# A change to a kernel

A Trainium2 kernel in raw Bass. Each change is traced through the code before it is run; then its result is given, and at the end why.

## The inputs

From the reference program:

~~~python
kernel_name = 'mk_gnn_preln_d4_gnn_r32_3f9e62'
~~~

The reference program's inputs, by name, type and shape:

~~~text
x: float32 [3125, 64]
src: int32 [53125]
dst: int32 [53125]
edge_attr_32: float32 [53125, 32]
edge_attr_64: float32 [53125, 64]
edge_weight: float32 [53125]
edge_weight_n2: float32 [53125]
L0_gnn_u: float32 [16, 1]
L0_gnn_W1: float32 [97, 128]
L0_gnn_b1: float32 [128]
L0_gnn_W2: float32 [128, 64]
L0_gnn_b2: float32 [64]
L1_gnn_W: float32 [64, 512]
L1_gnn_att_src: float32 [8, 64]
L1_gnn_att_dst: float32 [8, 64]
L1_gnn_bias: float32 [64]
L2_gnn_W1_msg: float32 [192, 64]
L2_gnn_b1_msg: float32 [64]
L2_gnn_W2_msg: float32 [64, 64]
L2_gnn_b2_msg: float32 [64]
L2_gnn_W1_upd: float32 [128, 64]
L2_gnn_b1_upd: float32 [64]
L2_gnn_W2_upd: float32 [64, 64]
L2_gnn_b2_upd: float32 [64]
L3_gnn_W: float32 [64, 64]
L3_gnn_b: float32 [64]
L3_gnn_deg_coeff: float32 [2]
L3_gnn_coeff_param: float32 [3]
L3_gnn_scale_param: float32 [1]
~~~

## The kernel

This version passes the check below. Parts that the changes do not touch are left out, as marked.

~~~python
import concourse.bass as bass
from concourse import mybir
from contextlib import ExitStack
F32 = mybir.dt.float32
BF16 = mybir.dt.bfloat16
I32 = mybir.dt.int32
ALU = mybir.AluOpType
ACT = mybir.ActivationFunctionType
AX = mybir.AxisListType
P = 128
N = 3125
E = 53125
# ... lines 13 to 15 left out
J = 440
L = P * J
SORT_W = 512
SORT_L = P * SORT_W
CP = L // SORT_W
TB = 44
NBLK = J // TB
RING = 2
BIG = 3.4028235e38
KEY_ONE = 1 << 28
D = 64
H = 8
WIN = 16
NWIN = 196
ACC_W = 200
IB = 12
BODIES = 54
ITEMS = IB * BODIES
IBW = 16
RR = 100
# ... lines 36 to 38 left out
AHEAD = 2
SAVED = NBLK - 2
QB = 11
QH = H * QB
# ... lines 43 to 46 left out
FLAT = TB + 1
SETTLE = 10
LAST = ((0, 24), (24, 12), (36, 8))
# ... lines 50 to 52 left out
PAIRS = [(2 * i, min(2, NT - 2 * i)) for i in range((NT + 1) // 2)]
# ... lines 54 to 67 left out
        self.after = sb("after" + name, [P, J])
# ... lines 69 to 79 left out
            self.begin = sb("begin" + name, [P, NT], I32)
# ... lines 81 to 84 left out
        K = Kern()
        K.nc, K.a, K.out = nc, a, out
        K.semaphores, K.gathers = [], []
        def sb(n, s, d=F32):
            return top.enter_context(nc.sbuf_tensor(n, s, d))
        def dram(n, s, d=F32):
            return nc.dram_tensor(n, s, d, kind="Internal").ap()
        K.ident = sb("ident", [P, P])
        K.x = sb("x", [P, NT, D])
        K.hn = sb("hn", [P, NT, D])
        K.by_src = Order("s", sb, dram)
        K.by_dst = Order("d", sb, dram)
        K.meta = sb("meta", [P, J, 2], I32)
        K.st = sb("st", [P, D])
        K.nodes = sb("nodes", [P, J])
        K.keepc = sb("keepc", [CP, SORT_W])
        K.nxc = sb("nxc", [CP, 1])
        K.nmc = sb("nmc", [CP, 2])
        K.node0c = sb("node0c", [CP, 1], I32)
        K.nodec = sb("nodec", [CP, SORT_W])
        K.base = sb("base", [P, J])
        K.co = sb("co", [P, 5])
        K.co_parts = sb("co_parts", [P, 8])
        K.item_out = sb("item_out", [1, BODIES, IBW], I32)
        K.body_w = sb("body_w", [1, BODIES], I32)
        K.item_slot = sb("item_slot", [1, BODIES, IBW], I32)
        K.item_first = sb("item_first", [1, BODIES], I32)
        K.srct = sb("srct", [P, J], I32)
        K.cid = sb("cid", [P, SORT_W], I32)
        K.head_edge, K.head_row = (K.cid[:, SORT_W // 2 + i * AHEAD * TB:SORT_W // 2 + (i + 1) * AHEAD * TB] for i in range(2))
        K.pcol = sb("pcol", [P, 1], I32)
        K.iot = sb("iot", [P, NP])
        K.sums0 = dram("sums0", (L, D))
        K.sums2 = dram("sums2", (L, D))
        K.sums3 = dram("sums3", (L, D))
        K.recd = dram("recd", (P, J, RR), I32)
        K.tabT = dram("tabT", (R_BASE + NP, D))
        K.tabE = dram("tabE", (L, D))
        K.tabS = dram("tabS", (2 * NP, D))
        K.keepd = dram("keep_rows", (CP, SORT_W + 1))
        K.wholed = dram("whole_rows", (2, CP))
        K.headd = dram("head_rows", (CP, H))
        K.pairs = dram("pairs", (SORT_L,), I32)
        K.share = dram("share", (NP,))
        K.tab1 = dram("tab1", (NP, R1))
        K.tab3 = dram("tab3", (NP * R3N // R3, R3))
        K.tab3n = K.tab3.rearrange("a b -> (a b)").rearrange("(n r) -> n r", r=R3N)
        K.g1 = dram("g1", (P, J, D + 1))
# ... lines 133 to 155 left out
                    K.heads = ph.sb("heads", [P, AHEAD, TB, D])
# ... lines 157 to 169 left out
    for n, after in zip(nums, nums[1:] + [-1]):
# ... lines 171 to 175 left out
    K.semaphores = K.rows.sems + K.recent
# ... lines 177 to 202 left out
        self.K, self.nc, self.name, self.st = K, K.nc, name, ExitStack()
# ... lines 204 to 208 left out
    def sb(self, n, s, d=F32):
        return self.st.enter_context(self.nc.sbuf_tensor(f"{self.name}_{n}", s, d))
# ... lines 211 to 225 left out
        self.ranked, self.loaded, ph.K.by_src.indexed = ph.sems("ranked", "loaded", "indexed")
def sort_sources(K):
    nc = K.nc
    W = SORT_W
# ... lines 230 to 238 left out
        loaded, step, turned, copied, done_, stored = ph.sems("loaded", "step", "turned", "copied", "done", "stored")
# ... lines 240 to 334 left out
    ready = None
# ... lines 336 to 385 left out
    m, c, ready, d = turn
# ... lines 387 to 393 left out
    m, c, ready, d = turn
# ... lines 395 to 426 left out
        rows = [ph.ps(f"rows{i}", (P, 3 * 512)).rearrange("p (w j) -> p w j", j=512) for i in range(2)]
        after_p = ph.ps("after_p")
        keyed, loaded, hot, fetched, counted, begun, shifted, stored, blank = ph.sems(
            "keyed", "loaded", "hot", "fetched", "counted", "begun", "shifted", "stored", "blank")
# ... lines 431 to 435 left out
        keep, after, node0, fk, nm = by.keep, by.after, by.node0, by.fk, by.nm
# ... lines 437 to 563 left out
def rounds(engine, body, n=None):
# ... lines 565 to 568 left out
    def __init__(self, ph, width, dt=F32, size=RING, rows=True):
        self.size = size
        self.rows = ph.sb("rows", [P, size, TB, width], dt) if rows else None
# ... lines 572 to 577 left out
def gather_blocks(nc, pool, ring, table, index, ready, last=None, axis=0, ahead=0):
# ... lines 579 to 590 left out
def pieces(ring, last, ahead=0):
# ... lines 592 to 607 left out
def by_entry(t):
    return t.rearrange("p f j -> p j f")
def flat(t):
    return t.rearrange("p f j -> p (f j)")
def collect(K, by, table, nsum, res, pool_ahead=False):
# ... lines 613 to 626 left out
        begun, made, pm, got = ph.sems("begun", "made", "pm", "got")
        K.recent = K.recent + [got]
# ... lines 629 to 696 left out
def node_dense(K, name, feat, F, w1, hid, func, b1, w2, put, w1d=None, pool_ahead=False, send=None, after=None):
# ... lines 698 to 700 left out
    with Phase(K, name) as ph:
# ... lines 702 to 707 left out
        turned, moved, second, used = ph.sems("turned", "moved", "second", "used")
# ... lines 709 to 714 left out
        C = D if two else hid
        with Step(nc, pool_ahead) as block:
# ... lines 717 to 731 left out
            def _(pe):
                for t in range(n_groups + 2):
# ... lines 734 to 757 left out
                    if two and t >= 2:
# ... lines 759 to 762 left out
                        for k in range(groups[u][1]):
                            last = nc.tensor.matmul(pc[u % 2][:, k * C:(k + 1) * C], ht[:, u % 2, k * P:(k + 1) * P], W2[:, :],
# ... lines 765 to 794 left out
        self.K = K
# ... lines 796 to 831 left out
def layer0_finish(K, edges):
    nc = K.nc
    with Phase(K, "l0f") as ph:
# ... lines 835 to 875 left out
        node_dense(K, "l0m", feat, 97, K.a["L0_gnn_W1"], 128, ACT.Relu, K.a["L0_gnn_b1"], K.a["L0_gnn_W2"], put, pool_ahead=True,
                   after=norm.centre)
        norm.finish(K)
def layer1_table(K):
    nc = K.nc
    with Phase(K, "t1") as ph:
        W = ph.sb("W", [D, H, D])
        at = ph.sb("at", [D, 2, H, D])
# ... lines 884 to 919 left out
def src_to_tiles(K):
    nc = K.nc
    with Phase(K, "s2t") as ph:
# ... lines 923 to 928 left out
        turn = ph.ps("turn")
        loaded, ready, turned = ph.sems("loaded", "ready", "turned")
        with Step(nc, True) as block:
# ... lines 932 to 959 left out
            def _(pe):
                pe.wait_ge(ready, 1)
                for g in range(4):
                    last = nc.tensor.transpose(turn[:, g * P:g * P + CP], srcf[:, g * P:(g + 1) * P], K.ident[0:CP, 0:CP])
# ... lines 964 to 983 left out
        bank = [ph.ps(f"bank{i}") for i in range(2)]
# ... lines 985 to 1072 left out
        self.W = ph.sb("W", [P, H, 2 * D])
# ... lines 1074 to 1077 left out
def layer1_tail(K, T):
# ... lines 1079 to 1086 left out
    with Phase(K, "l1f") as ph:
# ... lines 1088 to 1090 left out
        at = [ph.sb(f"at{i}", [P, H, 4, 8, WIN])[:, :, :, :, :] for i in range(2)]
# ... lines 1092 to 1095 left out
        po, back = ph.ps("po"), ph.ps("back")
        pd, pe_ = ([ph.ps(f"{n}{i}") for i in range(2)] for n in "de")
        scaled, turned, moved, headed, kept, returned = ph.sems("scaled", "turned", "moved", "headed", "kept", "returned")
        added, spread, rooted, normed, turned2, moved2 = ph.sems("added", "spread", "rooted", "normed", "turned2", "moved2")
        second, tabled = ph.sems("second", "tabled")
        stored, scattered = ph.sems("stored", "scattered")
        last = NT % 2 and len(PAIRS) - 1
        def wide_of(u):
            return D if u == last else P
        K.tab_stored = [(stored, 48 * len(quads)), (scattered, 16 * NT)]
# ... lines 1106 to 1350 left out
        self.stored, self.shared, self.folded = ph.sems("stored", "shared", "folded")
        self.stores = NBLK - 1 + len(LAST)
def layer2_weights(K, T):
    nc = K.nc
    with Phase(K, "w2") as ph:
        low, W2m, wide, b2m, b2u, more = T.low, T.W2m, T.wide, T.b2m, T.b2u, T.more
        turn = ph.ps("turn")
        prod = ph.ps("prod")
        loaded, turned, blank, laid, made, counted = ph.sems("loaded", "turned", "blank", "laid", "made", "counted")
        with Step(nc, meet=False) as block:
# ... lines 1361 to 1379 left out
            def _(pe):
                pe.wait_ge(loaded, 13 * 16)
                nc.tensor.transpose(turn[0:D, 0:D], W2m[:, :], K.ident[0:D, 0:D]).then_inc(turned, 1)
                pe.wait_ge(laid, 1)
                nc.tensor.matmul(prod[:, 0:D], wide[:, :], low[:, :], start=True, stop=True)
                nc.tensor.matmul(prod[0:2, D:2 * D], T.b2w[:, :], low[:, :], start=True, stop=True).then_inc(made, 1)
                pe.wait_ge(T.folded, 1)
            @block.vector
            def _(dve):
# ... lines 1389 to 1410 left out
                dve.wait_ge(made, 1)
                for i in range(2):
                    own = slice(i * D, (i + 1) * D)
                    v.tensor_copy(T.Wr[own, own], prod[own, 0:D])
                    v.tensor_scalar(T.v[:, own], prod[0:2, D:2 * D], T.half[:, i:i + 1], None, ALU.mult)
                v.drain().then_inc(T.folded, 1)
def layer2_gather(K, T):
    nc = K.nc
    with Phase(K, "l2g") as ph:
# ... lines 1420 to 1423 left out
        mix_banks = ph.ps("mix", (P, 6 * 512))
        pair = ph.ps("pair", (P, 2 * 512))
        turn, own = pair[:, 0:512], pair[:, 512:]
        at = ph.sb("at", [P, 2 * P])
        shared, turned, moved, projected = ph.sems("shared", "turned", "moved", "projected")
        keeps = ph.sb("keeps", [P, D * FLAT])
# ... lines 1430 to 1435 stand in the diff
        blank = ph.sem("blank")
        got, mixed, acted, scanned, packed, kept, trailed = ph.sems(
            "got", "mixed", "acted", "scanned", "packed", "kept", "trailed")
        last = [ph.gather_sem(f"last{i}") for i in range(len(LAST))]
        stored = T.stored
        freed = [ph.sem(f"freed{s}") for s in range(RING)]
        out = K.sums2.rearrange("(p j) d -> p j d", p=P)
        parts = pieces(ring, last, AHEAD)
        def cut(t, n):
            return t[:, 0:D * (n + 1)].rearrange("p (f j) -> p f j", f=D)
        with Step(nc, pool_ahead=True) as block:
            @block.gpsimd
            def _(pool):
# ... lines 1449 to 1453 left out
                def ready(b, s, it):
# ... lines 1455 to 1458 left out
            def _(sp):
# ... lines 1460 to 1464 left out
                for i, (b, c0, n, landed, count) in enumerate(parts):
                    sp.wait_ge(packed, i + 1)
                    sp.dma_start(out[:, b * TB + c0:b * TB + c0 + n, :], sums[:, c0:c0 + n, :]).then_inc(stored, 16)
            @block.tensor
            def _(pe):
                pe.wait_ge(shared, 48)
                for t, (w, n) in enumerate(GROUPS):
                    m, rows = pairs_of((w, n))
                    if t:
                        pe.wait_ge(moved, 2 * t - 1)
# ... lines 1475 to 1477 left out
                    pe.wait_ge(moved, 2 * t + 1)
# ... lines 1479 to 1482 left out
                    nc.tensor.matmul(own[0:rows, 0:m * P], T.Wn[0:rows, 0:rows], at[0:rows, 0:m * P], start=False, stop=True).then_inc(projected, 1)
            @block.scalar
            def _(act):
                def project(t):
                    if t:
# ... lines 1488 to 1490 left out
                        nc.scalar.copy(T.own[0:rows, w * D:w * D + m * P], own[0:rows, 0:m * P]).then_inc(moved, 1)
                    if t < NG:
                        m, rows = pairs_of(GROUPS[t])
                        act.wait_ge(turned, t + 1)
                        nc.scalar.copy(at[0:rows, 0:m * P], turn[0:rows, 0:m * P]).then_inc(moved, 1)
                def mask(t, row, i, done):
                    b, c0, n, landed, count = parts[i]
# ... lines 1498 to 1500 left out
                    nc.scalar.copy(cut(t, n)[:, :, 1:], row[:, js].unsqueeze(1).to_broadcast([P, D, n])).then_inc(done, 1)
                act.wait_ge(blank, 1)
                mask(keeps, K.by_dst.keep, 0, kept)
                for i, (b, c0, n, landed, count) in enumerate(parts):
                    mix = cut(mix_banks, n)
                    mask(afters, K.by_dst.after, i, trailed)
                    act.wait_ge(mixed, i + 1)
                    nc.scalar.activation(mix[:, :, 1:], mix[:, :, 1:], ACT.Silu).then_inc(acted, 1)
# ... lines 1509 to 1513 left out
                    nc.scalar.copy(sums[:, c0:c0 + n, :], by_entry(mix[:, :, 1:])).then_inc(packed, 1)
# ... lines 1515 to 1517 left out
            def _(dve):
# ... lines 1519 to 1522 left out
                v.memset(K.st[:, :], 0.0)
                v.drain().then_inc(blank, 1)
                dve.wait_ge(got, 16)
                v.tensor_copy(q[:, :], first[:, :])
                v.tensor_scalar(begins[:, :], K.by_dst.keep[:, :], -1.0, 1.0, ALU.mult, ALU.add)
                v.drain()
# ... lines 1529 to 1547 stand in the diff
                    v.tensor_tensor_scan(flat(mix), keeps[:, 0:size], flat(mix), 0.0, ALU.mult, ALU.add)
                    v.drain()
# ... lines 1550 to 1555 stand in the diff
                    dve.wait_ge(trailed, i + 1)
                    v.tensor_tensor_scan(flat(mix), afters[:, 0:size], flat(mix), 0.0, ALU.mult, ALU.add)
                    v.drain()
                    v.tensor_copy(K.st[:, :], mix[:, :, n])
                    v.drain().then_inc(scanned, 1)
def layer2_tail(K, T):
    nc = K.nc
    by = K.by_dst
    with Phase(K, "l2t") as ph:
# ... lines 1565 to 1573 left out
        at, both, ht, ft = (ph.sb(n, [P, 2, 2 * P]) for n in ("at", "both", "ht", "ft"))
# ... lines 1575 to 1580 left out
        made, crossed, carry, kept, joined = ph.sems("made", "crossed", "carry", "kept", "joined")
        averaged, turned, moved, first, acted, second = ph.sems("averaged", "turned", "moved", "first", "acted", "second")
        spread, rooted, normed, turned3, moved3, third = ph.sems("spread", "rooted", "normed", "turned3", "moved3", "third")
        added, summed, tabled, stored = ph.sems("added", "summed", "tabled", "stored")
        K.tab3_stored = (stored, NG * 16)
# ... lines 1586 to 1588 left out
        with Step(nc, pool_ahead=True) as block:
# ... lines 1590 to 1603 left out
            def _(pe):
                pe.wait_ge(made, 1)
                nc.tensor.matmul(pc[0][0:D, 0:P], nmb[:, :], K.ident[:, :], start=True, stop=True)
                nc.tensor.transpose(pc[1][0:D, 0:P], K.st[:, :], K.ident[:, :]).then_inc(crossed, 1)
                pe.wait_ge(made, 2)
                nc.tensor.transpose(pc[1][:, P:P + D], shf[:, :], K.ident[0:D, 0:D]).then_inc(crossed, 1)
                pe.wait_ge(made, 3)
# ... lines 1611 to 1619 left out
                def project(t):
# ... lines 1621 to 1623 left out
                    if t >= 2:
                        pe.wait_ge(moved, t - 1)
# ... lines 1626 to 1630 left out
                    pe.wait_ge(moved, t + 1)
# ... lines 1632 to 1651 left out
                pe.wait_ge(moved, NG)
# ... lines 1653 to 1674 left out
            def _(act):
# ... lines 1676 to 1682 left out
                def keep(t):
# ... lines 1684 to 1687 left out
                    nc.scalar.copy(at[0:rows, t % 2, 0:m * P], pa[t % 2][0:rows, 0:m * P]).then_inc(moved, 1)
# ... lines 1689 to 1706 left out
                for t in range(NG + 2):
                    if t < NG:
# ... lines 1709 to 1712 left out
                        nc.scalar.copy(ft[0:rows, t % 2, 0:m * P], pd[t % 2][0:rows, 0:m * P]).then_inc(moved3, 1)
# ... lines 1714 to 1720 left out
            def _(dve):
# ... lines 1722 to 1798 left out
                def table(u):
# ... lines 1800 to 1818 left out
        self.stored, = ph.sems("stored")
        self.stores = NBLK - 1 + len(LAST)
def layer3_gather(K, T):
    nc = K.nc
    C1 = D + 1
    with Phase(K, "l3g") as ph:
# ... lines 1825 to 1827 left out
        prod = ph.sb("prod", [P, TB, D])
        sums, stored = T.sums, T.stored
# ... lines 1830 to 1837 left out
        blank, got, spread, masked, scanned, packed, cut_masked = ph.sems(
            "blank", "got", "spread", "masked", "scanned", "packed", "cut_masked")
        last = [ph.gather_sem(f"last{i}") for i in range(len(LAST))]
# ... lines 1841 to 1847 left out
        with Step(nc, pool_ahead=True) as block:
            @block.gpsimd
            def _(pool):
# ... lines 1851 to 1853 left out
                def ready(b, s, it):
# ... lines 1855 to 1863 left out
            def _(act):
                def mask(t, i, done):
                    b, c0, n, landed, count = parts[i]
# ... lines 1867 to 1869 left out
                def turn_rows(i):
                    b, c0, n, landed, count = parts[i]
# ... lines 1872 to 1894 left out
            def _(dve):
# ... lines 1896 to 1904 left out
                for i, (b, c0, n, landed, count) in enumerate(parts):
# ... lines 1906 to 1908 left out
                    mix = whole[:, 0:D, :]
# ... lines 1910 to 1944 left out
def layer3_tail(K, T):
    nc = K.nc
    by = K.by_src
    with Phase(K, "l3t") as ph:
# ... lines 1949 to 1959 left out
        made, crossed, carry, done, stored = ph.sems("made", "crossed", "carry", "done", "stored")
        with Step(nc) as block:
# ... lines 1962 to 1968 left out
            def _(pe):
                pe.wait_ge(made, 1)
                nc.tensor.matmul(nmp[0:D, 0:P], nmb[:, :], K.ident[:, :], start=True, stop=True)
                nc.tensor.transpose(stp[0:D, 0:P], K.st[:, :], K.ident[:, :]).then_inc(crossed, 1)
                pe.wait_ge(made, 2)
                nc.tensor.transpose(stp[:, P:P + D], shf[:, :], K.ident[0:D, 0:D]).then_inc(crossed, 1)
                pe.wait_ge(made, 3)
# ... lines 1976 to 1981 left out
            def _(dve):
# ... lines 1983 to 1986 left out
                v.drain().then_inc(made, 1)
# ... lines 1988 to 1993 left out
                v.drain().then_inc(made, 1)
# ... lines 1995 to 1997 left out
                v.drain().then_inc(made, 1)
# ... lines 1999 to 2027 left out
def sort_destinations(K):
    nc = K.nc
    W = SORT_W
# ... lines 2031 to 2040 left out
        loaded, step, turned, copied, done_, stored = ph.sems("loaded", "step", "turned", "copied", "done", "stored")
# ... lines 2042 to 2071 left out
def layer0_pass(K):
    nc = K.nc
    with Phase(K, "l0g") as ph:
        ring = ph.sb("rows", [P, RING, TB, RR], I32)
        K.bound = ph.sb("bound", [P, J])
        gathered = [ph.sem(f"gathered{b}") for b in range(NBLK)]
        saved = [ph.sem(f"saved{s}") for s in range(RING)]
        K.gathers, K.recent = [(k, TB * 16) for k in gathered], list(gathered) + saved
        begun = ph.sem("begun")
        list_setup(K, K.by_src)
        with Step(nc, pool_ahead=True) as block:
            @block.gpsimd
            def _(pool):
                pool.wait_ge(K.by_src.indexed, 1)
                pool.sem_inc(begun, 1)
                for b in range(NBLK):
# ... lines 2088 to 2090 left out
                    for j in range(TB):
# ... lines 2092 to 2095 left out
                        nc.gpsimd.indirect_dma_start(
                            out=ring[:, s, j, :], out_offset=None, in_=K.a["rec_s"],
                            in_offset=bass.IndirectOffsetOnAxis(ap=K.by_src.ent[:, c:c + 1], axis=0)
# ... lines 2099 to 2102 left out
        with Phase(K, "er") as eph:
            edges = EdgeRows(K, eph, ring, gathered, saved)
            layer0_sums(K, edges)
            layer0_finish(K, edges)
UNIT_PAIRS = [(k, min(4, TB // 2 - k)) for k in range(0, TB // 2, 4)]
NU = len(UNIT_PAIRS)
class EdgeRows:
# ... lines 2110 to 2118 stand in the diff
        self.blank, self.laid, self.flipped, self.moved, self.multiplied, self.placed, self.edged, self.copied, self.packed, self.stored = ph.sems(
            "blank", "laid", "flipped", "moved", "multiplied", "placed", "edged", "copied", "packed", "stored")
    def banks(self, ph):
        self.turn, self.prod = ph.ps("turn"), ph.ps("prod")
    def rows(self, b):
        return self.work[:, b % RING] if b < SAVED else self.ring[:, b % RING]
    def wait_rows(self, engine, b):
        if b < SAVED:
            engine.wait_ge(self.loaded[b % RING], (b // RING + 1) * 16)
        else:
            engine.wait_ge(self.gathered[b], TB * 16)
    def load_weights(self, sp):
        sp.wait_ge(self.blank, 1)
        for i in range(2):
            sp.dma_start(self.W[i * D:(i + 1) * D, i * D:(i + 1) * D], self.K.a["L2_gnn_W1_msg"][0:D, :]).then_inc(self.laid, 16)
    def load(self, sp, b):
        if b >= RING:
            sp.wait_ge(self.copied, b - RING + 1)
            sp.wait_ge(self.packed, (b - RING + 1) * NU)
        sp.wait_ge(self.saved[b % RING], (b // RING + 1) * 16)
# ... lines 2139 to 2145 stand in the diff
        if b == 0:
            pe.wait_ge(self.laid, 32)
        for u, (k, n) in enumerate(UNIT_PAIRS):
            i = b * NU + u
            pe.wait_ge(self.packed, i + 1)
            pe.wait_ge(self.moved, i) if i else None
            for q in range(n):
                lt = nc.tensor.transpose(self.turn[:, q * P:(q + 1) * P], self.at[:, 0, q * P:(q + 1) * P], self.K.ident[:, :])
            lt.then_inc(self.flipped, 1)
            pe.wait_ge(self.moved, i + 1)
            pe.wait_ge(self.placed, i) if i else None
            for q in range(n):
# ... lines 2158 to 2204 stand in the diff
    with Phase(K, "l0s") as ph:
        feats = [ph.ps(f"feats{s}", (P, 3 * 512))[:, 0:half * FLAT].rearrange("p (f j) -> p f j", f=half) for s in range(RING)]
        edges.banks(ph)
        keeps = [ph.sb(f"keeps{s}", [P, half, FLAT]) for s in range(RING)]
        bounds = [ph.sb(f"bounds{s}", [P, half, FLAT]) for s in range(RING)]
        totals = [ph.sb(f"totals{s}", [P, half, FLAT]) for s in range(RING)]
        sums = ph.sb("sums", [P, TB, D])
        blank, filled, scanned, packed = ph.sems("blank", "filled", "scanned", "packed")
        stored = ph.sem("stored")
        K.summed = (stored, NBLK * 16)
        out = K.sums0.rearrange("(p j) d -> p j d", p=P)
        with Step(nc, pool_ahead=True) as block:
            @block.sync
            def _(sp):
# ... lines 2219 to 2221 left out
                for b in range(NBLK):
                    sp.wait_ge(packed, b + 1)
# ... lines 2224 to 2234 left out
            def _(act):
                def fill(b):
                    s, js = b % RING, slice(b * TB, (b + 1) * TB)
                    rows = edges.rows(b)
                    if b >= RING:
                        act.wait_ge(packed, b - 1)
                    fill_mask(nc.scalar, keeps[s], K.by_src.after, half, js)
                    fill_mask(nc.scalar, bounds[s], K.bound, half, js)
                    edges.wait_rows(act, b)
                    nc.scalar.copy(feats[s][:, :, 1:], rows[:, :, 0:half].bitcast(F32).rearrange("p j f -> p f j")).then_inc(filled, 1)
                    nc.scalar.copy(K.by_src.other[:, js], rows[:, :, half + 2])
                    nc.scalar.copy(K.meta[:, js, :], rows[:, :, half:half + 2]).then_inc(edges.copied, 1)
                def pack(b):
                    s = b % RING
                    act.wait_ge(scanned, b + 1)
                    if b:
                        act.wait_ge(stored, b * 16)
                    nc.scalar.copy(sums[:, :, 0:half], by_entry(totals[s][:, :, 1:]))
                    nc.scalar.copy(sums[:, :, half:], by_entry(feats[s][:, :, 1:])).then_inc(packed, 1)
                act.wait_ge(blank, 1)
# ... lines 2255 to 2263 stand in the diff
            def _(dve):
                v = nc.vector
                edges.begin(v)
                for s in range(RING):
                    v.memset(keeps[s][:, :, 0], 0.0)
                    v.memset(bounds[s][:, :, 0], -BIG)
                v.memset(K.st[:, 0:half], 0.0)
                v.memset(K.st[:, half:D], -BIG)
                v.drain().then_inc(blank, 1)
                for b in range(NBLK):
                    s = b % RING
                    dve.wait_ge(filled, b + 1)
                    v.tensor_copy(feats[s][:, :, 0], K.st[:, 0:half])
                    v.drain()
                    v.tensor_tensor_scan(flat(totals[s]), flat(keeps[s]), flat(feats[s]), 0.0, ALU.mult, ALU.add)
                    v.drain()
# ... lines 2280 to 2291 stand in the diff
        edges.banks(ph)
        with Step(nc, pool_ahead=True) as block:
            @block.tensor
            def _(pe):
# ... lines 2296 to 2305 stand in the diff
                sp.wait_ge(edges.stored, NBLK * 32)
class SourceRows:
    def __init__(self, K, ph):
        self.ring = K.ring1
        self.kept = [ph.sem(f"kept{s}") for s in range(RING)]
        self.stored = [ph.sem(f"stored{s}") for s in range(RING)]
# ... lines 2312 to 2318 left out
        self.heads = ph.sb("heads", [QH, NBLK])
        self.border = ph.sb("border", [P, 2, NBLK])
        self.window = ph.sb("window", [1, NBLK], I32)
def layer1_gather(K):
    nc = K.nc
    S = K.l1
    ring, kept, stored = S.ring, S.kept, S.stored
    with Step(nc, meet=False) as block:
        @block.gpsimd
        def _(pool):
# ... lines 2329 to 2331 left out
            def ready(b, s, it):
# ... lines 2333 to 2336 left out
def layer1_marks(K, T):
    nc = K.nc
    S = K.l1
    with Phase(K, "l1m") as ph:
# ... lines 2341 to 2343 left out
        both = ph.sb("both", [P, J])
        turn = ph.ps("turn")
        loaded, turned, saved = ph.sems("loaded", "turned", "saved")
        with Step(nc, True) as block:
            @block.sync
            def _(sp):
                ends = K.pairs[0:L].rearrange("(b r) -> r b", b=NBLK)
                with nc.allow_non_contiguous_dma(reason="one value per block, or per row of 512"):
                    sp.dma_start(raw[:, 0, :], ends[0:1, :].to_broadcast([P, NBLK])).then_inc(loaded, 16)
                    sp.dma_start(raw[:, 1, :], ends[L // NBLK - 1:, :].to_broadcast([P, NBLK])).then_inc(loaded, 16)
# ... lines 2354 to 2412 left out
def bodies_of(b):
    ready = [min(TB * (i + 1) // IB, BODIES) for i in range(NBLK)]
# ... lines 2415 to 2418 left out
class OrderSort:
    def __init__(self, K, ph, banks):
        self.K = K
# ... lines 2422 to 2430 left out
        self.step, self.turned, self.copied, self.done, self.stored = ph.sems("step", "sort_turned", "sort_copied", "done", "sorted")
        self.turns, self.upto = [], []
    def keys(self, v):
        K = self.K
# ... lines 2435 to 2467 left out
    def send(self, sp):
        K = self.K
# ... lines 2470 to 2472 left out
        sp.dma_start(K.by_dst.ent[:, :], K.by_dst.key[0:L].rearrange("(p j) -> p j", p=P)).then_inc(self.stored, 16)
    def entries(self, v, dve):
        K = self.K
# ... lines 2476 to 2496 left out
def layer1_stream(K, T):
    nc = K.nc
    S = K.l1
    W = SORT_W
    ring = S.ring
    with Phase(K, "l1s") as ph:
        terms = ph.sb("terms", [P, 2, 4, QH])
        A = ph.sb("A", [QH, W])
        B = ph.sb("B", [QH, W])
        F = ph.sb("F", [QH, W])
        keep = ph.sb("keep", [QH, 2, W + 1])
        bound = ph.sb("bound", [QH, W + 1])
        whole = ph.sb("whole", [1, 2, 2, QH])
        last = ph.sb("last", [QH, 1])
        tot = ph.sb("tot", [1, QH])
        shf = ph.sb("shf", [1, 2, QH])
        ini = ph.sb("ini", [QH, 1])
# ... lines 2514 to 2518 left out
        bank_s, bank_d, misc, sup = ph.ps("bank_s"), ph.ps("bank_d"), ph.ps("misc"), ph.ps("sup")
        back = misc[:, 0:4 * QH].rearrange("p (g h c) -> p g h c", g=4, h=H)
# ... lines 2521 to 2524 left out
        turned, made, crossed, ready, expd, returned, heaped = ph.sems(
            "turned", "made", "crossed", "ready", "expd", "returned", "heaped")
        swapped, weighed, multiplied, added, zeroed, softened, laid = ph.sems(
# ... lines 2528 to 2531 left out
        with Step(nc, True) as block:
            @block.vector
            def _(dve):
# ... lines 2535 to 2542 left out
                def carry(b, i):
                    v.drain().then_inc(made, 1)
# ... lines 2545 to 2550 left out
                    v.drain().then_inc(made, 1)
                    dve.wait_ge(crossed, 4 * b + 2 * i + 2)
                    v.tensor_copy(ini[:, :], col)
                    v.drain()
                def soften(b):
                    s = b % 2
                    kp = keep[:, s, 0:W]
                    dve.wait_ge(masked[s], (b // 2 + 1) * (H + 2) * 16)
                    v.tensor_scalar(bound[:, :], keep[:, s, :], -0.5, BIG, ALU.add, ALU.mult)
                    v.tensor_scalar(whole[:, s], whole[:, s], -0.5, BIG, ALU.add, ALU.mult)
                    v.drain()
# ... lines 2562 to 2592 stand in the diff
                    marks = lambda m: m.rearrange("p (c g) -> p g c", g=4).unsqueeze(2).to_broadcast([P, 4, H, QB])
                    for i in range(2):
                        for gg in range(4):
                            v.tensor_tensor(S.hw[:, gg::4, i * H:(i + 1) * H].rearrange("p c h -> p h c"), back[:, gg],
                                            S.ends[:, i, b * TB + gg:(b + 1) * TB:4].unsqueeze(1).to_broadcast([P, H, QB]), ALU.mult)
                    for gg in range(4):
                        lt = v.tensor_tensor(S.ex[:, b * TB + gg:(b + 1) * TB:4, :].rearrange("p c h -> p h c"), back[:, gg],
# ... lines 2600 to 2610 left out
                def add(n):
                    w, = values(nc, K.body_w[0:1, n:n + 1], mybir.EngineType.DVE, ACC_W - IB)
                    dve.wait_ge(multiplied, n + 1)
# ... lines 2614 to 2633 left out
            def _(pe):
                pe.wait_ge(zeroed, 1)
                ident = K.ident
                def body(n):
# ... lines 2638 to 2651 left out
                    lt.then_inc(multiplied, 1)
                for b in range(NBLK):
# ... lines 2654 to 2661 left out
                    for i in range(2):
                        pe.wait_ge(made, 4 * b + 2 * i + 1)
                        nc.tensor.transpose(row, last[:, :], ident[0:QH, 0:QH]).then_inc(crossed, 1)
                        pe.wait_ge(made, 4 * b + 2 * i + 2)
# ... lines 2666 to 2680 left out
            def _(act):
                for b in range(NBLK):
# ... lines 2683 to 2692 left out
                    act.wait_ge(ready, b + 1)
                    nc.scalar.activation(F[:, :], F[:, :], ACT.Exp).then_inc(expd, 1)
# ... lines 2695 to 2697 left out
            def _(sp):
# ... lines 2699 to 2710 left out
                for b in range(NBLK):
                    if b + 2 < NBLK:
                        masks(b + 2)
                    for n in bodies_of(b):
# ... lines 2715 to 2719 left out
                        if n >= 2:
                            sp.wait_ge(multiplied, n - 1)
# ... lines 2722 to 2725 left out
def layer1_borders(K, peaks, sup, pa, wt, g, A, B):
    nc = K.nc
    S = K.l1
    C1 = D + 1
    with Phase(K, "l1b") as ph:
# ... lines 2731 to 2739 left out
        peak = A[0:H, 80:120].rearrange("h (i q) -> h i q", i=2)
# ... lines 2741 to 2745 left out
        moved, peaked, valued, powered, spread_, scaled, placed, factored = ph.sems(
            "moved", "peaked", "valued", "powered", "spread", "scaled", "placed", "factored")
        small = sup
        at = lambda b: pa[0][0:D, b * C1 + (512 - 7 * C1) * (b >= 7):][:, 0:C1]
# ... lines 2750 to 2848 left out
        self.stored = [ph.sem(f"stored{i}") for i in range(3)]
        self.count = [len(range(i, NBLK, 3)) * 16 for i in range(3)]
        self.headed = [ph.sem(f"headed{b}") for b in range(AHEAD)]
def source_rows(K):
    nc = K.nc
    with Phase(K, "t2") as ph:
        S = K.t2
# ... lines 2856 to 2861 left out
        got, spread, scanned, packed = ph.sems("got", "spread", "scanned", "packed")
        rows = K.tabT[0:L].rearrange("(p j) d -> p j d", p=P)
        with Step(nc, pool_ahead=True) as block:
# ... lines 2865 to 2893 left out
            def _(act):
                def turn(b):
# ... lines 2896 to 2907 left out
            def _(dve):
# ... lines 2909 to 2918 left out
                for b in range(NBLK):
                    mix = mixes[b % 2]
# ... lines 2921 to 2930 left out
        K.recent = K.recent + S.stored + S.headed + [K.l1.got, got, K.tab_stored[1][0]]
# ... lines 2932 to 2937 left out
def edge_rows(K, b):
    return K.ring1.rows[:, b].rearrange("p j r -> p (j r)")[:, 0:TB * D].rearrange("p (j d) -> p j d", d=D)
# ... lines 2940 to 2971 left out
~~~

## The check

Each version is built for the chip and then run in the instruction-level simulator with its race detector on. The run must end, and the outputs must be finite and agree with the reference within bounds. A version can fail by a data race, a semaphore race, a deadlock, NaN or inf, wrong values, a read of memory that it has not written, or a refusal by the build. The simulator fills memory that was never written with NaN and refuses most reads of bytes that still belong to an earlier tile. The race detector takes semaphore waits and drains, with what follows from them, as order. Queue order serves between TensorE's matmuls and transposes, except in the row-tile case below; on another engine it does not order a compute instruction's write after an earlier compute instruction's read, whatever the distance. It also counts as data races, when nothing orders them, two engines on one PSUM bank and 32-partition quadrant, reads included; two matmuls from different row tiles of one tiling mode into one bank and quadrant; and two Pool instructions in which different Q7 cores both read or both write the same 16 partitions, the cores being counted from each operand's start partition. A wait on an engine's compute instruction covers its earlier compute instructions. Most reads of SBUF or PSUM bytes last written under another tensor's name are refused, padding included.

## Change 1, to the kernel above

~~~diff
--- before.py
+++ after.py
@@ -1430,6 +1430,7 @@
         afters = ph.sb("afters", [P, D * FLAT])
         none = ph.sb("none", [P, D])
         begins = ph.sb("begins", [P, J])
+        begins_at = mix_banks[:, D * FLAT:]
         sums = T.sums
         first = ph.sb("first", [P, D])
         q = ph.sb("q", [P, D])
@@ -1529,19 +1530,19 @@
                 for i, (b, c0, n, landed, count) in enumerate(parts):
                     s = b % RING
                     mix, size = cut(mix_banks, n), D * (n + 1)
+                    begin = begins_at[:, i % 2 * TB:i % 2 * TB + n]
                     if i:
                         dve.wait_ge(packed, i)
+                    v.tensor_copy(begin, begins[:, b * TB + c0:b * TB + c0 + n])
+                    v.drain()
                     if b < AHEAD:
                         rows = K.heads[:, b]
                         dve.wait_ge(K.ring1.gathered[b], K.ring1.base[b] + (NBLK // RING + 1) * TB * 16)
                         dve.wait_ge(K.t2.headed[b], TB * 16)
-                        v.tensor_tensor(rows, rows, edge_rows(K, b), ALU.add)
-                        v.drain()
                     else:
                         rows = ring.rows[:, s, c0:c0 + n, :]
                         dve.wait_ge(landed, count)
-                    v.tensor_tensor(by_entry(mix[:, :, 1:]), rows,
-                                    begins[:, b * TB + c0:b * TB + c0 + n].unsqueeze(2).to_broadcast([P, n, D]), ALU.mult)
+                    v.tensor_tensor(by_entry(mix[:, :, 1:]), rows, begin.unsqueeze(2).to_broadcast([P, n, D]), ALU.mult)
                     dve.wait_ge(kept, i + 1)
                     v.tensor_copy(mix[:, :, 0], q[:, :])
                     v.drain()
@@ -1550,6 +1551,9 @@
                     v.tensor_copy(q[:, :], mix[:, :, n])
                     v.drain()
                     v.tensor_tensor(by_entry(mix[:, :, 1:]), by_entry(mix[:, :, 1:]), rows, ALU.add)
+                    if b < AHEAD:
+                        v.drain()
+                        v.tensor_tensor(by_entry(mix[:, :, 1:]), by_entry(mix[:, :, 1:]), edge_rows(K, b), ALU.add)
                     v.tensor_copy(mix[:, :, 0], K.st[:, :]).then_inc(freed[s], 1)
                     v.drain().then_inc(mixed, 1)
                     dve.wait_ge(acted, i + 1)
@@ -2110,9 +2114,8 @@
     def __init__(self, K, ph, ring, gathered, saved):
         self.K, self.ring, self.gathered, self.saved = K, ring, gathered, saved
         self.work = ph.sb("work", [P, RING, TB, RR], I32)
-        self.E = ph.sb("E", [P, FLAT, D])
-        self.back = ph.sb("back", [P, TB, D])
-        self.last = ph.sb("last", [P, D])
+        self.E = ph.sb("E", [P, TB, D])
+        self.back = ph.sb("back", [P, TB + 1, D])
         self.at = ph.sb("at", [P, 2, 4 * P])
         self.W = ph.sb("W", [P, P])
         self.loaded = [ph.sem(f"loaded{s}") for s in range(RING)]
@@ -2139,7 +2142,7 @@
         sp.dma_start(self.work[:, b % RING], self.K.recd[:, b * TB:(b + 1) * TB, :]).then_inc(self.loaded[b % RING], 16)
     def store(self, sp, b):
         sp.wait_ge(self.edged, b + 1)
-        for table, rows in ((self.K.tabE, self.E[:, 1:, :]), (self.K.tabT[0:L], self.back[:, :, :])):
+        for table, rows in ((self.K.tabE, self.E[:, :, :]), (self.K.tabT[0:L], self.back[:, 0:TB, :])):
             sp.dma_start(table.rearrange("(p j) d -> p j d", p=P)[:, b * TB:(b + 1) * TB, :], rows).then_inc(self.stored, 16)
     def project(self, pe, b):
         nc = self.K.nc
@@ -2158,47 +2161,52 @@
                 lt = nc.tensor.matmul(self.prod[:, q * P:(q + 1) * P], self.at[:, 1, q * P:(q + 1) * P], self.W[:, :],
                                       start=True, stop=True)
             lt.then_inc(self.multiplied, 1)
-    def move(self, act, b):
-        nc, rows = self.K.nc, self.rows(b)
-        def pack(u):
+    def pack(self, act, b, u):
+        k, n = UNIT_PAIRS[u]
+        i = b * NU + u
+        if i:
+            act.wait_ge(self.flipped, i)
+        self.K.nc.scalar.copy(self.at[:, 0, 0:n * P].rearrange("p (j d) -> p j d", d=D),
+                              self.rows(b)[:, 2 * k:2 * (k + n), RR - D:].bitcast(F32)).then_inc(self.packed, 1)
+    def move(self, act, b, units):
+        for u in units:
             k, n = UNIT_PAIRS[u]
             i = b * NU + u
-            act.wait_ge(self.flipped, i) if i else None
-            nc.scalar.copy(self.at[:, 0, 0:n * P].rearrange("p (j d) -> p j d", d=D),
-                           rows[:, 2 * k:2 * (k + n), RR - D:].bitcast(F32)).then_inc(self.packed, 1)
-        self.wait_rows(act, b)
-        pack(0)
-        for u, (k, n) in enumerate(UNIT_PAIRS):
-            i = b * NU + u
+            if u == 0:
+                self.wait_rows(act, b)
+                self.pack(act, b, 0)
             act.wait_ge(self.flipped, i + 1)
-            act.wait_ge(self.multiplied, i) if i else None
-            nc.scalar.copy(self.at[:, 1, 0:n * P], self.turn[:, 0:n * P]).then_inc(self.moved, 1)
+            if i:
+                act.wait_ge(self.multiplied, i)
+            self.K.nc.scalar.copy(self.at[:, 1, 0:n * P], self.turn[:, 0:n * P]).then_inc(self.moved, 1)
             if u + 1 < NU:
-                pack(u + 1)
+                self.pack(act, b, u + 1)
     def begin(self, v):
         v.memset(self.W[:, :], 0.0)
-        v.memset(self.last[:, :], 0.0)
+        v.memset(self.back[:, 0, :], 0.0)
         v.drain().then_inc(self.blank, 1)
-    def differ(self, dve, b):
-        v, E = self.K.nc.vector, self.E
-        if b:
-            dve.wait_ge(self.stored, b * 32)
-        v.tensor_copy(E[:, 0, :], self.last[:, :])
-        for u, (k, n) in enumerate(UNIT_PAIRS):
+    def differ(self, dve, b, units):
+        v = self.K.nc.vector
+        for u in units:
+            k, n = UNIT_PAIRS[u]
             i = b * NU + u
+            c0, c1 = 2 * k, 2 * (k + n)
+            if u == 0 and b:
+                dve.wait_ge(self.stored, b * 32)
+                v.tensor_copy(self.back[:, 0, :], self.back[:, TB, :])
             dve.wait_ge(self.multiplied, i + 1)
-            v.tensor_copy(E[:, 1 + 2 * k:1 + 2 * (k + n), :],
-                          self.prod[:, 0:n * P].rearrange("p (j d) -> p j d", d=D)).then_inc(self.placed, 1)
-        v.drain()
-        after = self.K.by_src.after[:, b * TB:(b + 1) * TB]
-        if b:
-            v.tensor_tensor(self.back[:, :, :], E[:, 0:TB, :], after.unsqueeze(2).to_broadcast([P, TB, D]), ALU.mult)
-        else:
-            v.memset(self.back[:, 0:1, :], 0.0)
-            v.tensor_tensor(self.back[:, 1:, :], E[:, 1:TB, :], after[:, 1:].unsqueeze(2).to_broadcast([P, TB - 1, D]), ALU.mult)
-        v.tensor_copy(self.last[:, :], E[:, TB, :])
-        v.drain()
-        v.tensor_tensor(self.back[:, :, :], E[:, 1:, :], self.back[:, :, :], ALU.subtract).then_inc(self.edged, 1)
+            made = self.prod[:, 0:n * P].rearrange("p (j d) -> p j d", d=D)
+            m = min(c1 - c0, J - 1 - (b * TB + c0))
+            after = self.K.by_src.after[:, b * TB + c0 + 1:b * TB + c0 + 1 + m]
+            if u == 0:
+                v.drain()
+            v.tensor_tensor(self.back[:, c0 + 1:c0 + 1 + m, :], made[:, 0:m, :], after.unsqueeze(2).to_broadcast([P, m, D]), ALU.mult)
+            v.tensor_copy(self.E[:, c0:c1, :], made)
+            v.drain()
+            v.tensor_tensor(self.back[:, c0:c1, :], made, self.back[:, c0:c1, :], ALU.subtract).then_inc(self.placed, 1)
+            v.drain()
+            if u == NU - 1:
+                v.sem_inc(self.edged, 1)
 def layer0_sums(K, edges):
     nc = K.nc
     half = D // 2
@@ -2255,9 +2263,11 @@
                 fill(0)
                 fill(1)
                 for b in range(NBLK):
+                    if b < NBLK - 1:
+                        edges.move(act, b, range(2))
                     pack(b)
                     if b < NBLK - 1:
-                        edges.move(act, b)
+                        edges.move(act, b, range(2, NU))
                     if b + RING < NBLK:
                         fill(b + RING)
             @block.vector
@@ -2280,12 +2290,14 @@
                     v.tensor_copy(feats[s][:, :, 0], K.st[:, half:D])
                     v.tensor_copy(K.st[:, 0:half], totals[s][:, :, TB])
                     v.drain()
+                    if b < NBLK - 1:
+                        edges.differ(dve, b, range(1))
                     v.tensor_tensor_scan(flat(feats[s]), flat(bounds[s]), flat(feats[s]), 0.0, ALU.min, ALU.max)
                     v.drain()
                     v.tensor_copy(K.st[:, half:D], feats[s][:, :, TB])
                     v.drain().then_inc(scanned, 1)
                     if b < NBLK - 1:
-                        edges.differ(dve, b)
+                        edges.differ(dve, b, range(1, NU))
 def last_edges(K, edges):
     nc = K.nc
     with Phase(K, "er9") as ph:
@@ -2296,10 +2308,10 @@
                 edges.project(pe, NBLK - 1)
             @block.scalar
             def _(act):
-                edges.move(act, NBLK - 1)
+                edges.move(act, NBLK - 1, range(NU))
             @block.vector
             def _(dve):
-                edges.differ(dve, NBLK - 1)
+                edges.differ(dve, NBLK - 1, range(NU))
             @block.sync
             def _(sp):
                 edges.store(sp, NBLK - 1)
@@ -2562,31 +2574,33 @@
                     v.memset(inside(whole[:, s])[:, 0, :, 0:1], -BIG)
                     v.memset(inside(whole[:, s])[:, 1, :, QB - 1:], -BIG)
                     dve.wait_ge(turned, 2 * b + 1)
-                    v.scalar_tensor_tensor(B[:, :], kp, 0.0, bank_d[0:QH, :], ALU.is_equal, ALU.mult)
-                    v.drain()
-                    v.tensor_tensor_scan(A[:, :], kp, B[:, :], S.heads[:, b:b + 1], ALU.mult, ALU.add)
+                    logit, peak = bank_s[0:QH, :], bank_d[0:QH, :]
+                    v.scalar_tensor_tensor(peak, kp, 0.0, peak, ALU.is_equal, ALU.mult)
+                    v.drain()
+                    v.tensor_tensor_scan(A[:, :], kp, peak, S.heads[:, b:b + 1], ALU.mult, ALU.add)
                     v.drain()
                     dve.wait_ge(turned, 2 * b + 2)
-                    v.tensor_tensor(A[:, :], bank_s[0:QH, :], A[:, :], ALU.add)
-                    v.drain()
-                    v.scalar_tensor_tensor(A[:, :], A[:, :], 0.2, A[:, :], ALU.mult, ALU.max)
-                    v.drain()
-                    v.tensor_tensor_scan(F[:, :], bound[:, 0:W], A[:, :], -BIG, ALU.min, ALU.max)
+                    v.tensor_tensor(peak, logit, A[:, :], ALU.add)
+                    v.tensor_tensor(A[:, :], logit, A[:, :], ALU.add)
+                    v.drain()
+                    v.scalar_tensor_tensor(logit, A[:, :], 0.2, peak, ALU.mult, ALU.max)
+                    v.drain()
+                    v.tensor_tensor_scan(F[:, :], bound[:, 0:W], logit, -BIG, ALU.min, ALU.max)
                     v.drain()
                     v.tensor_copy(last[:, :], F[:, W - 1:])
                     carry(b, 0)
-                    v.tensor_tensor_scan(B[:, :], bound[:, 0:W], A[:, :], ini[:, 0:1], ALU.min, ALU.max)
-                    v.drain()
-                    v.tensor_tensor_scan(F[:, ::-1], bound[:, 1:][:, ::-1], B[:, ::-1], -BIG, ALU.min, ALU.max)
+                    v.tensor_tensor_scan(peak, bound[:, 0:W], logit, ini[:, 0:1], ALU.min, ALU.max)
+                    v.drain()
+                    v.tensor_tensor_scan(F[:, ::-1], bound[:, 1:][:, ::-1], peak[:, ::-1], -BIG, ALU.min, ALU.max)
                     v.drain()
                     v.tensor_copy(last[:, :], F[:, 0:1])
                     carry(b, 1)
-                    v.tensor_tensor_scan(F[:, ::-1], bound[:, 1:][:, ::-1], B[:, ::-1], ini[:, 0:1], ALU.min, ALU.max)
+                    v.tensor_tensor_scan(F[:, ::-1], bound[:, 1:][:, ::-1], peak[:, ::-1], ini[:, 0:1], ALU.min, ALU.max)
                     v.drain().then_inc(softened, 1)
                     v.tensor_copy(peaks[:, 0, b:b + 1], F[:, 0:1])
                     v.tensor_copy(peaks[:, 1, b:b + 1], F[:, W - 1:])
                     v.drain()
-                    v.tensor_tensor(F[:, :], A[:, :], F[:, :], ALU.subtract).then_inc(ready, 1)
+                    v.tensor_tensor(F[:, :], logit, F[:, :], ALU.subtract).then_inc(ready, 1)
                     dve.wait_ge(returned, b + 1)
                     js = slice(b * TB, (b + 1) * TB)
                     by_tile = lambda t: t.rearrange("p (c g) h -> p g h c", g=4)
~~~

### Trace

1. The hunks, in order.
 - `layer2_gather`: adds `begins_at`, a tail of the PSUM tensor `mix_banks`; copies a piece of `begins` there; adds `edge_rows` into `mix` after the first scan instead of into `rows` before it.
 - `EdgeRows`: `E` shrinks to TB rows, `back` grows to TB+1, `last` goes; `store` slices change; `move` and `differ` take unit ranges; `placed` moves to the subtract; `edged` becomes a `sem_inc`.
 - `layer0_sums`: calls are split around `pack` and the second scan; in `last_edges` they take `range(NU)`.
 - `soften`: PSUM views `logit` (`bank_s`) and `peak` (`bank_d`) replace the scratch `B` and partly `A`.

2. `begins_at`: `mix_banks` has 6*512 = 3072 columns and `D * FLAT` = 2880, so 192 columns are free in bank 5. With `i % 2 * TB`, the uses are 0..43 and 44..87. The tensor is fp32, and VectorE may write 4-byte dtypes there. `begin` is written before `v.drain()` and read after it. For i ≥ 1 the copy stands behind `dve.wait_ge(packed, i)`, after ScalarE's last printed `mix` access of piece i-1, so bank 5 is not shared at that time. Trip i+2 rewrites the same half after many drains. Closed.

3. Operand count: does any new instruction take two PSUM inputs, the second of which the Trainium skill's PSUM page says reads as zeros? `mix` comes from `rows` (SBUF) and `begin` (PSUM); the later adds take `mix` and an SBUF operand. `differ` pairs `made` with `after` or `back`, both SBUF. In `soften` each instruction takes only one of `logit` and `peak` as an input. Closed.

4. Edge addition: the old code put `edge_rows` into `rows` before the multiply by `begin`; the new code leaves it out of that product. Values agree if the segment's opening entry has a zero edge row. L = 56320, E + N = 56250, so one entry per node fits at each segment start, but the record contents are left out. This stays a value risk. Ordering: `mix + rows`, `v.drain()`, `mix + edge_rows`, then a copy to column 0 carrying `freed`, then the drain for `mixed`. The in-place second add is drained from the first, and column 0 is disjoint from `1:`.

5. `differ`: TB/2 = 22 gives units (0,4),(4,4),(8,4),(12,4),(16,4),(20,2), NU = 6. At b=0, u=0: `back[:, 0]` is zero from `begin`, and `back[1:9]` gets `made * after`. After a drain, `back[0:8] = made - back[0:8]` increments `placed` and drains. Unit 1 writes `back[9:17]` and subtracts 8..15, with `back[8]` coming from unit 0. At b=9, last unit, c0=40: m = min(4, 439-436) = 3, so `after` ends at 440 and `back[44]` is not needed. At b=1, `back[0]` is copied from `back[44]` after `stored` ≥ 32, and the `u == 0` drain precedes any rewrite. `placed` stands on the last read of `made`, which PE awaits before reusing `prod`. `edged` follows a drain. Closed for data.

6. Can the split deadlock? At b=4 ScalarE moves units 0 and 1 before `pack(4)`. PE's unit 0 needs `placed` ≥ 24, supplied by block 3. `multiplied` reaches 25, VectorE does unit 0 and `placed` reaches 25, then the scan and `scanned`. ScalarE's unit 1 needs `flipped` ≥ 26 and `multiplied` ≥ 25, both reachable. VectorE's unit 0 also needs `stored` ≥ 128, from `store(3)`; its place in the sync loop is left out. On printed lines no cycle appears.

7. `soften`, banks: `logit` now lives until the `ready` subtract, `peak` until the last scan into F. PE's transposes for the next block are left out, with their waits. PE's block b feeds `crossed`, and later `returned` needs ScalarE's `expd`, which follows `ready`; in that order the banks are free. The printed lines do not show a conflict.

8. `soften`, the middle instructions:
 `v.tensor_tensor(peak, logit, A[:, :], ALU.add)`
 `v.tensor_tensor(A[:, :], logit, A[:, :], ALU.add)`
 The drain comes only after the second. The first reads all of A, 88 partitions by 512 fp32. The second writes the same bytes. Is anything between them? No `v.drain()`, no wait, no semaphore. The drain before `dve.wait_ge(turned, 2 * b + 2)` precedes both, and the one after follows both. This is a write after an earlier read on VectorE. The check says queue order does not order that there, at any distance. The old block had one in-place add and drains around each step, so it had no such pair.

9. Could the pipeline flush that the Trainium skill's VectorE page describes between operations serve? That page calls it a start-to-start gap and not a data-visibility fence, and the check counts only waits and explicit drains. The two accesses stay unordered in every block, from b=0 to 9.

10. Other neighbours in the hunk: `scalar_tensor_tensor(logit, A, 0.2, peak)` follows a drain, so its write of `logit` is ordered after both reads. The scan into `peak` follows the drain in `carry`. The `peaks` copies of F are drained before F is rewritten.

11. Weighing: the unordered read and write of A occur on every schedule, inside the first block of the layer 1 stream. The unseen edge-row values and sync ordering are only possible faults. The forecast is a data race reported on A.

Verdict before the run: it fails with a data race (chance of passing: 10 in 100).

### Result

The version passed the check.

## Why change 1 passed

A near version failed with a data race:

~~~text
PsumBankConflict: PSUM bank conflict (core 0): DVE WRITE(l2g_mix) and the earlier Activation READ(l2g_mix) both use PSUM bank 5, partitions 0-31, and nothing orders them: the earlier instruction is Activation instruction #408 and engine DVE is only synchronized with Activation instructions through #406.
Prior Instruction I-29187 : ACT TensorCopy wait:S[l2g_scanned]>=1 out=[dt.float32@l2o_sums_set:[[2816, 128], [1, 2816]]] in=[dt.float32@l2g_mix_set+1:[[3072, 128], [1, 44], [45, 64]]]  update:S[l2g_packed]++1
Current Instruction I-29328 : DVE TensorCopy out=[dt.float32@l2g_mix_set+2924:[[3072, 128], [1, 44]]] in=[dt.float32@l2g_begins_set+44:[[440, 128], [1, 44]]] 
~~~

From that version to this one:

~~~diff
--- before.py
+++ after.py
@@ -1532,8 +1532,8 @@
                     mix, size = cut(mix_banks, n), D * (n + 1)
                     begin = begins_at[:, i % 2 * TB:i % 2 * TB + n]
-                    v.tensor_copy(begin, begins[:, b * TB + c0:b * TB + c0 + n])
-                    v.drain()
                     if i:
                         dve.wait_ge(packed, i)
+                    v.tensor_copy(begin, begins[:, b * TB + c0:b * TB + c0 + n])
+                    v.drain()
                     if b < AHEAD:
                         rows = K.heads[:, b]
~~~

The easiest place to break is bank 5 of `mix_banks`. `begins_at` starts at column 64 * 45 = 2880, while the bank starts at column 2560, so the new scratch shares it with columns 2560 to 2879 of `mix`. ScalarE still reads those for piece i-1 in `nc.scalar.copy(sums[:, c0:c0 + n, :], by_entry(mix[:, :, 1:])).then_inc(packed, 1)`.

What holds is `dve.wait_ge(packed, i)` standing before `v.tensor_copy(begin, ...)`.

The near version had that copy first. Its message names the pair: the ScalarE read from `l2g_mix_set+1`, which increments `l2g_packed`, and the DVE write at `l2g_mix_set+2924`. That is 2880 + 44, the half for i = 1, with source offset 44. The columns are disjoint, but the bank and partitions 0-31 are shared, and DVE was synchronized only through #406, not #408. `packed` ≥ 1 covers the read. The deciding rule, that a bank and quadrant may not be used by two engines at once, is in the message, and the Trainium skill's PSUM page gives it as a real hardware error.

The two adds in `soften` that share `A` were not reported. The printed text does not say why; likely because the second also reads the bytes it overwrites.

The trace in hindsight. Step 8 went wrong. It took `v.tensor_tensor(peak, logit, A[:, :], ALU.add)` followed by `v.tensor_tensor(A[:, :], logit, A[:, :], ALU.add)` as a certain race. The missing drain is real, but certainty of a report was assumed. The second add reads all of `A` in the same pattern as it writes it, and step 8 did not weigh whether the detector treats this differently from a plain later write. The stated rule on a write after an earlier read would suggest a report, the run gave none, and the printed code does not settle the reason.

Step 9 leaned on the VectorE page's warning that the flush is no visibility fence. What that page measures is a read after a write; it does not measure this write after a read. Step 11's forecast of a race report on `A`, and the verdict, rest on step 8 and fall with it.

Step 2 did reach the line that matters, `dve.wait_ge(packed, i)`, and counted the 192 spare columns correctly. Step 4's possible value fault did not show as wrong values in the run.

To carry over. When scratch moves into the unused tail of a PSUM tensor, check that each write there waits for the other engine's earlier accesses to the same bank, even at disjoint columns; the write that failed here was that of i = 1, not the first. A warning measured for a read after a write does not by itself settle a write after a read.
